# A change to a kernel

A Trainium2 kernel in raw Bass. Each change is traced through the code before it is run; then its result is given, and at the end why.

## The inputs

From the reference program:

~~~python
kernel_name = 'mk_decoder_preln_d4_seqx_r4_55d34e'
~~~

The reference program's inputs, by name, type and shape:

~~~text
x: float32 [8, 100, 256]
ctx_1024: float32 [8, 361, 256]
ctxb_2048x8: float32 [8, 361, 8]
mask_Bx1x1xS2_if1: int32 [8, 1, 1, 361]
mask_BxSxS2_bk0: bool [8, 100, 361]
L0_attn_w_q: float32 [16, 64, 256]
L0_attn_w_k: float32 [16, 64, 256]
L0_attn_w_v: float32 [16, 64, 256]
L0_attn_w_o: float32 [1024, 256]
L0_xattn_Wq: float32 [256, 256]
L0_xattn_bq: float32 [256]
L0_xattn_Wk: float32 [256, 256]
L0_xattn_bk: float32 [256]
L0_xattn_Wv: float32 [256, 256]
L0_xattn_bv: float32 [256]
L0_xattn_Wo: float32 [256, 256]
L0_xattn_bo: float32 [256]
L0_ffn_Ws1: float32 [256, 128]
L0_ffn_Ws2: float32 [128, 256]
L0_ffn_W1: float32 [8, 256, 128]
L0_ffn_W2: float32 [8, 128, 256]
L0_ffn_Wr: float32 [256, 8]
L1_attn_Wq: float32 [256, 256]
L1_attn_bq: float32 [256]
L1_attn_Wk: float32 [256, 256]
L1_attn_bk: float32 [256]
L1_attn_Wv: float32 [256, 256]
L1_attn_bv: float32 [256]
L1_attn_Wo: float32 [256, 256]
L1_attn_bo: float32 [256]
L1_xattn_Wq: float32 [256, 256]
L1_xattn_bq: float32 [256]
L1_xattn_Wk: float32 [256, 256]
L1_xattn_bk: float32 [256]
L1_xattn_Wv: float32 [256, 256]
L1_xattn_bv: float32 [256]
L1_xattn_Wo: float32 [256, 256]
L1_xattn_bo: float32 [256]
L1_ffn_gate_w: float32 [256, 8]
L1_ffn_gate_b: float32 [8]
L1_ffn_w1: float32 [8, 256, 1024]
L1_ffn_b1: float32 [8, 1024]
L1_ffn_w2: float32 [8, 1024, 256]
L1_ffn_b2: float32 [8, 256]
L1_ffn_ws1: float32 [256, 1024]
L1_ffn_bs1: float32 [1024]
L1_ffn_ws2: float32 [1024, 256]
L1_ffn_bs2: float32 [256]
L2_attn_delta: float32 [256, 2, 1]
L2_attn_alpha: float32 [256, 2, 1]
L2_attn_beta: float32 [256, 2, 1]
L2_attn_gamma: float32 [256, 2]
L2_attn_omega: float32 [256]
L2_xattn_Wq: float32 [256, 256]
L2_xattn_Wkv: float32 [512, 256]
L2_xattn_Wout: float32 [256, 256]
L2_ffn_Wr: float32 [8, 256]
L2_ffn_W1: float32 [8, 256, 1024]
L2_ffn_W2: float32 [8, 1024, 256]
L3_attn_q_c: float32 [64, 256]
L3_attn_beta: float32 [16]
L3_attn_Wq: float32 [256, 256]
L3_attn_bq: float32 [256]
L3_attn_Wk: float32 [256, 256]
L3_attn_bk: float32 [256]
L3_attn_Wv: float32 [256, 256]
L3_attn_bv: float32 [256]
L3_attn_Wo: float32 [256, 256]
L3_attn_bo: float32 [256]
L3_xattn_Wq: float32 [256, 256]
L3_xattn_Wk: float32 [256, 256]
L3_xattn_Wv: float32 [256, 256]
L3_xattn_Wo: float32 [256, 256]
L3_xattn_bo: float32 [256]
L3_ffn_Wg: float32 [256, 256]
L3_ffn_bg: float32 [256]
L3_ffn_We: float32 [8, 256, 256]
L3_ffn_be: float32 [8, 256]
~~~

## The kernel

This version passes the check below. Parts that the changes do not touch are left out, as marked.

~~~python
from contextlib import ExitStack
import numpy as np
import concourse.bass as bass
from concourse import mybir
B, S, E = 8, 100, 256
P = 128
KC = E // P
SKV = 361
CH = 121
NCH = 3
PADKV = CH * NCH
LAST = SKV - CH * (NCH - 1)
EPS = 1e-5
# ... lines 14 to 19 left out
I32 = mybir.dt.int32
# ... lines 21 to 25 left out
        self.nc, self.ctx, self.dram = nc, ctx, dram
        self.x = ctx.enter_context(nc.sbuf_tensor("x", [S, B, E], F32))
        self.ident = ctx.enter_context(nc.sbuf_tensor("ident", [P, P], F32))
        self.stats = ctx.enter_context(nc.sbuf_tensor("stats", [S, B, 6], F32))
        self.moments = ctx.enter_context(nc.sbuf_tensor("moments", [S, B, 2], F32))
        self.std = ctx.enter_context(nc.sbuf_tensor("std", [S, B, 1], F32))
        self.rstd = ctx.enter_context(nc.sbuf_tensor("rstd", [S, B, 1], F32))
        self.wide = ctx.enter_context(nc.psum_tensor("wide", [P, 4, 512], F32))
        self.turned = ctx.enter_context(nc.psum_tensor("turned", [P, 2, 512], F32))
        self.summed = ctx.enter_context(nc.psum_tensor("summed", [P, 2, 512], F32))
        self.tiles = None
        self.sems = []
    def sem(self, name):
        self.sems.append(self.nc.alloc_semaphore(name=name))
# ... lines 40 to 49 left out
def load_weights(sp, net, pairs, loaded):
    for tile, source in pairs:
        sp.dma_start(tile, source).then_inc(loaded, 16)
    return 16 * len(pairs)
# ... lines 54 to 64 left out
def norm_stats_scalar(act, net, var_ready, std_ready):
    act.wait_ge(var_ready, 1)
    act.activation(net.std[:], net.std[:], ACT.Sqrt).then_inc(std_ready, 1)
def normalise(dve, net, out, b):
    return dve.tensor_scalar(out, net.x[:, b, :], net.moments[:, b, 0:1], net.rstd[:, b, :],
                             ALU.subtract, ALU.mult)
def keep_busy(pe, net, count):
    for _ in range(count):
        pe.matmul(net.summed[:, 1, 0:P], net.ident[:], net.ident[:], start=True, stop=True)
# ... lines 74 to 79 left out
class Context:
    def __init__(self, net, ctx, name):
        self.tile = ctx.enter_context(net.nc.sbuf_tensor(name, [P, B, KC, SKV], F32))
        self.parts = ((0, 2), (2, 5), (5, B))
        self.loaded = [net.nc.alloc_semaphore(name=f"{name}_loaded{n}") for n in range(len(self.parts))]
    def load(self, sp, net, which=(0, 1, 2)):
# ... lines 86 to 89 left out
        for (b0, _), loaded in zip(self.parts, self.loaded):
            if b0 == b:
                engine.wait_ge(loaded, 16)
class RowTiles:
    def __init__(self, net, ctx, name):
        self.kt = ctx.enter_context(net.nc.sbuf_tensor(name + "_kt", [P, 2, B, KC, PADKV], F32))
        self.q4 = ctx.enter_context(net.nc.sbuf_tensor(name + "_q4", [P, 2, B, KC, S], F32))
class Ahead:
    KEYS = [("k", b, m) for b in range(B) for m in range(KC)]
    V_PARTS = ((0, 2), (2, NCH))
    def __init__(self, net, ctx):
        self.net = net
        self.kt = ctx.enter_context(net.nc.sbuf_tensor("ahead_kt", [P, B, KC, SKV], F32))
        self.v = ctx.enter_context(net.nc.sbuf_tensor("ahead_v", [CH, B, NCH, E], F32))
        self.wk = ctx.enter_context(net.nc.sbuf_tensor("ahead_wk", [P, KC, E], F32))
        self.wv = ctx.enter_context(net.nc.sbuf_tensor("ahead_wv", [P, KC, E], F32))
# ... lines 106 to 111 left out
    def project(self, pe, what, u):
        kind, b, i = what
        bank, ctxt = self.bank(u), self.net.context.tile
# ... lines 115 to 118 left out
        for c in range(*self.V_PARTS[i]):
            at = (c - self.V_PARTS[i][0]) * E
# ... lines 121 to 124 left out
    def copy(self, act, what, u):
        kind, b, i = what
        bank = self.bank(u)
# ... lines 128 to 136 left out
class Soon:
    KEYS = [(b, m) for b in range(B) for m in range(KC)]
# ... lines 139 to 144 stand in the diff
        self.net = net
        self.wk, self.wv = sb("wk", [P, KC, E]), sb("wv", [P, KC, E])
        self.bk, self.bv = sb("bk", [P, KC]), sb("bv", [P, E])
# ... lines 148 to 155 stand in the diff
        sp.dma_start(self.bk[:], dram["l1x_bk"]).then_inc(self.keys_loaded, 16)
        sp.dma_start(self.wv[:], dram["l1x_wv"]).then_inc(self.values_loaded, 16)
# ... lines 158 to 172 left out
def l0_attn(net):
    nc, dram = net.nc, net.dram
    H, D = 16, 64
    HD = H * D
    MC = HD // P
    PAIRS = B // 2
    OCTETS = 2 * B
    PS = 2 * S
    J = MC // 2
    HALF = HD // 2
    order = [("xt", 0, 0)]
# ... lines 184 to 186 left out
        pair, at = divmod(o, 4)
# ... lines 188 to 206 left out
    RING = 3
    with ExitStack() as ctx:
        def sb(name, shape, dt=F32):
            return ctx.enter_context(nc.sbuf_tensor("l0a_" + name, shape, dt))
        wq, wk, wv = (sb(n, [P, KC, HD]) for n in ("wq", "wk", "wv"))
        wo = sb("wo", [P, MC, E])
        causal = sb("causal", [S, S])
        xn = sb("xn", [S, 2, 2, E])
        xt = sb("xt", [P, 2, KC, PS])
        qt, kt = sb("qt", [P, 2, MC, PS]), sb("kt", [P, 2, MC, PS])
# ... lines 217 to 223 left out
        sem = {n: net.sem("l0a_" + n) for n in (
            "x0_loaded", "x1_loaded", "ident_loaded", "qk0_loaded", "qk1_loaded", "causal_loaded", "wv_loaded", "wo_loaded",
            "var_ready", "std_ready", "xn_ready", "unit_psum", "unit0_free", "unit1_free", "unit2_free",
            "s_psum", "s_taken", "s_ready", "e_ready", "p_ready", "pt_psum", "pt_ready", "y_psum", "y_ready")}
        unit_free = [sem[f"unit{i}_free"] for i in range(RING)]
        scored, turned, weighed = net.wide[0:S, 0:2, 0:J * S], net.turned[0:S, :, 0:J * S], net.summed[:, 1, 0:J * S]
        ring = (net.wide[:, 2, :], net.wide[:, 3, :], net.summed[:, 0, :])
# ... lines 231 to 238 left out
                sp.dma_start(net.ident[:], dram["ident"]).then_inc(sem["ident_loaded"], 16)
# ... lines 240 to 259 left out
                        pe.wait_ge(sem["xn_ready"], n + 1)
# ... lines 261 to 370 left out
                    act.wait_ge(sem["var_ready"], n + 1)
                    act.activation(net.std[:, b0:b1], net.std[:, b0:b1], ACT.Sqrt).then_inc(sem["std_ready"], 1)
# ... lines 373 to 398 left out
                pool.wait_ge(sem["xn_ready"], 1)
# ... lines 400 to 417 left out
                def normal(pair):
                    if pair >= 2:
                        wait_written(dve, ("xt", pair - 2, 0))
                    for a in range(2):
                        last = normalise(dve, net, xn[:, pair % 2, a, :], 2 * pair + a)
                    last.then_inc(sem["xn_ready"], 1)
                def moments(b0, b1):
                    for b in range(b0, b1):
                        dve.bn_stats(net.stats[:, b, :], net.x[:, b, :])
                    dve.drain()
                    for b in range(b0, b1):
                        dve.bn_aggr(net.moments[:, b, :], net.stats[:, b, :])
                    dve.drain()
                    dve.tensor_scalar(net.std[:, b0:b1], net.moments[:, b0:b1, 1:2], EPS, None, ALU.add).then_inc(sem["var_ready"], 1)
                def invert(b0, b1, ready):
                    dve.wait_ge(sem["std_ready"], ready)
# ... lines 434 to 459 left out
def cross_attn16(net, name, rope=False, biases=False, key_mask=False, fresh=False, spread=False):
    nc, dram = net.nc, net.dram
    H, D, V, Q = 16, 16, 32, 4
    W = D + 1
    NQ = H // Q
    QUADS = B * NQ
    SCALE = D ** -0.5
    R = 32
    MASKED = -2.0 ** 100
    TURN = (2, 3, 0, 1)
    LOW = 400
    HALF = B // 2
    COLS = HALF * S
    GROUPS = tuple((b, b + 2) for b in range(0, B, 2)) if spread else ((0, 2), (2, 4), (4, B))
    ctxt = None if fresh else net.context.tile
    kt, q4 = net.tiles.kt, net.tiles.q4
# ... lines 476 to 488 stand in the diff
        if rope:
            cos, sin = sb("cos", [P, SKV]), sb("sin", [P, SKV])
        bo = sb("bo", [S, E]) if name + "_bo" in dram else None
        if key_mask:
            maskrow = sb("maskrow", [B, KC, PADKV])
# ... lines 494 to 500 stand in the diff
        pt = pt[0:CH, 0:2 * Q * NCH * S].rearrange("p (h c s) -> p h c s", h=2 * Q, c=NCH)
        q2 = sb("q2", [P, 2, S])
        v1 = net.soon.v1 if spread else net.given.v1 if fresh else sb("v1", [CH, B, NCH, H * W + V - W])
# ... lines 504 to 508 left out
        sem = {n: net.sem(name + "_" + n) for n in (
            "wk_loaded", "wv_loaded", "wq_loaded", "wo_loaded", "rope_loaded", "words_loaded", "row_loaded",
            "var_ready", "std_ready", "ones_ready", "q4_clear", "kt_clear", "mask_ready", "mask_stored", "valid_ready",
            "unit_psum", "unit0_free", "unit1_free", "unit2_free", "unit3_free", "xn_ready", "xt_ready", "some_ready", "moved", "rotated",
            "v_psum", "v_ready", "k_ready", "q_ready", "kt0_spread", "kt1_spread", "kt2_spread", "q0_spread", "q1_spread",
            "kt0_pool", "kt1_pool", "kt2_pool", "q0_pool", "q1_pool", "mask_spread",
            "s_psum", "m_ready", "mt_psum", "q2_ready", "t_even", "t_odd", "p_ready", "w_psum", "sums_ready",
            "back_psum", "y_ready", "yt_psum", "yt_ready", "out_psum", "out_done")}
        unit_free = [sem[f"unit{i}_free"] for i in range(4)]
        kt_spread = net.soon.kt_spread if spread else [sem[f"kt{i}_spread"] for i in range(len(GROUPS))]
        q_spread = [sem[f"q{i}_spread"] for i in range(2)]
# ... lines 520 to 523 left out
        wide = net.wide
        scored = (net.turned[:, 0, :], net.turned[:, 1, :], net.summed[:, 0, :], net.summed[:, 1, :])
        v_bank = (net.turned, net.summed)
        SPREAD = 16 * (P // D) // (1 if fresh else 2)
        order = []
# ... lines 529 to 539 left out
        def freed(bank):
            return sum(u % 4 == bank for u in range(UNITS))
# ... lines 542 to 554 left out
        with nc.Block() as block:
            @block.sync
            def _(sp):
                if not fresh:
                    load_weights(sp, net, [(wk[:], dram[name + "_wk"])] + ([(bk[:], dram[name + "_bk"])] if biases else []), sem["wk_loaded"])
                if rope:
                    load_weights(sp, net, [(cos[:], dram["rope_cos"]), (sin[:], dram["rope_sin"])], sem["rope_loaded"])
                if not fresh:
                    load_weights(sp, net, [(wv[:], dram[name + "_wv"])] + ([(bv[:], dram[name + "_bv"] if rope else dram[name + "_bv"].partition_broadcast(P))] if biases else []),
# ... lines 564 to 570 stand in the diff
                if key_mask:
                    sp.wait_ge(sem["mask_ready"], 1)
                    sp.dma_start(dram_mask, maskrow[:]).then_inc(sem["mask_stored"], 16)
                    sp.wait_ge(sem["mask_stored"], 16)
                    for jj in range(2):
                        sp.dma_start(kt[W::R, jj], dram_mask.partition_broadcast(Q)).then_inc(sem["mask_spread"], 16)
                def spread_queries(half):
                    if fresh and half == 0:
                        sp.wait_ge(sem["q4_clear"], 1)
                    sp.wait_ge(sem["q_ready"], KC * (half + 1))
                    for j in range(0, P // D, 1 if fresh else 2):
                        to = R * (j % Q) + 1
                        sp.dma_start(q4[to:to + D, j // Q, half * HALF:(half + 1) * HALF], qt[j * D:(j + 1) * D, half * HALF:(half + 1) * HALF]).then_inc(q_spread[half], 16)
                def spread_keys(group):
                    b0, b1 = GROUPS[group]
                    if fresh:
                        sp.wait_ge(sem["kt_clear"], b1 // 2)
                    else:
                        sp.wait_ge(sem["kt_clear"], 1)
                        sp.wait_ge(sem["k_ready"], KC * b1)
                    for j in range(0, P // D, 1 if fresh else 2):
                        to = R * (j % Q) + 1
# ... lines 593 to 607 stand in the diff
                    bank = wide[:, u % 4, :]
# ... lines 609 to 614 left out
                        pe.wait_ge(sem["valid_ready"], 1)
                        last = pe.matmul(bank[:, 0:B * NCH], ones[:], valid[:], start=True, stop=True)
                    elif kind == "x":
                        pe.wait_ge(sem["xn_ready"], 2 * b + 2)
# ... lines 619 to 627 left out
                def values(b):
                    if b >= 2:
                        pe.wait_ge(v_free, b - 1)
                    for c in range(NCH):
                        bank = v_bank[c // 2][0:rows_of(c), b % 2, (c % 2) * E:(c % 2 + 1) * E]
# ... lines 633 to 635 left out
                def score(n, pair):
                    b, g = n // NQ, n % NQ
                    if pair == 0 and g == 0:
                        for group, (b0, _) in enumerate(GROUPS):
                            if b == b0:
# ... lines 641 to 647 stand in the diff
                    if n >= 1:
                        pe.wait_ge(sem["m_ready"], 2 * (n - 1) + pair + 1)
                    for i in (2 * pair, 2 * pair + 1):
                        pe.matmul(wide[0:S, i, 0:SKV], q4[R * i:R * (i + 1), g % 2, b, g // 2, :], kt[R * i:R * (i + 1), g % 2, b, g // 2, 0:SKV],
# ... lines 652 to 677 left out
                    last.then_inc(sem["w_psum"], 1)
# ... lines 679 to 701 left out
                def project_context():
                    pe.wait_ge(sem["wk_loaded"], 32 if biases else 16)
                    for t in range(B):
# ... lines 705 to 718 left out
                        if t in (2, 3):
                            if t == 2:
# ... lines 721 to 737 stand in the diff
                    pe.wait_ge(sem["row_loaded"], 16)
                score(0, 0)
                score(0, 1)
                if not fresh:
# ... lines 742 to 745 left out
                pe.wait_ge(sem["ones_ready"], 1)
# ... lines 747 to 759 left out
                for b in range(B + 2):
# ... lines 761 to 764 left out
                    if b >= 2:
# ... lines 766 to 773 stand in the diff
                    u = unit["k", b, m]
                    act.wait_ge(sem["unit_psum"], u + 1)
                    if biases:
                        act.activation(kd[:, b, m, 0:SKV], wide[:, u % 4, 0:SKV], ACT.Identity, bias=bk[:, m:m + 1]).then_inc(unit_free[u % 4], 1)
                    else:
                        act.activation(kd[:, b, m, 0:SKV], wide[:, u % 4, 0:SKV], ACT.Copy).then_inc(unit_free[u % 4], 1)
# ... lines 780 to 791 left out
                for t in range(B):
                    if rope and t == 1:
                        values(0)
                    if not rope and not fresh:
                        for m in range(KC):
                            keys(t, m)
# ... lines 798 to 804 stand in the diff
                def exps(n, turns):
                    for j in turns:
                        h = Q * n + j
                        act.wait_ge(t_psum[j % 2], h // 2 + 1)
                        if n >= 2:
                            act.wait_ge(sem["w_psum"], n - 1)
                        act.activation(pt[:, h % 8], scored[j][0:CH, 0:NCH * S].rearrange("s (c t) -> s c t", c=NCH), ACT.Exp).then_inc(sem["p_ready"], 1)
# ... lines 812 to 822 left out
                    act.wait_ge(sem["w_psum"], n + 1)
# ... lines 824 to 837 left out
            def _(pool):
                def spare_values():
                    pool.memset(v1[:, :, :, H * W:], 0.0)
                    pool.memset(v1[:, :, :, 0:H * W].rearrange("s b c (h w) -> s b c h w", w=W)[:, :, :, :, D:W], 1.0).then_inc(sem["ones_ready"], 1)
# ... lines 842 to 850 left out
                if fresh:
# ... lines 852 to 858 stand in the diff
                if fresh and not spread:
                    for pair in range(1, B // 2):
                        pool.memset(kt[:, :, 2 * pair:2 * pair + 2], -1.0)
# ... lines 862 to 877 left out
                    pool.drain().then_inc(sem["q_ready"], KC)
                def spread_queries(half):
                    pool.wait_ge(sem["q_ready"], KC * (half + 1))
                    for j in range(1, P // D, 2):
                        to = R * (j % Q) + 1
                        pool.dma_start(q4[to:to + D, j // Q, half * HALF:(half + 1) * HALF], qt[j * D:(j + 1) * D, half * HALF:(half + 1) * HALF]).then_inc(q_pool[half], 16)
                def spread_keys(group):
                    b0, b1 = GROUPS[group]
                    pool.wait_ge(sem["k_ready"], KC * b1)
                    for j in range(1, P // D, 2):
                        to = R * (j % Q) + 1
# ... lines 889 to 906 left out
            def _(dve):
                def rotate(kind, b):
                    n = place_of[kind, b]
                    if n >= 2:
                        dve.wait_ge(sem["rotated"], n - 1)
                    for m in range(KC):
                        u = unit[kind, b, m]
                        dve.wait_ge(sem["unit_psum"], u + 1)
                        if kind == "k":
                            got, shift, at = wide[:, u % 4, 0:SKV], bk[:, m:m + 1], slice(0, SKV)
                            by_cos, by_sin = cos[:], sin[:]
                            to_cos, to_sin = with_cos[:, n % 2, m, 0:SKV], with_sin[:, n % 2, m, 0:SKV]
                        else:
                            got, shift, at = wide[:, u % 4, 0:COLS].rearrange("p (b s) -> p b s", b=HALF), bq[:, m:m + 1], slice(0, COLS)
                            by_cos, by_sin = (t[:, 0:S].unsqueeze(1).broadcast_to([P, HALF, S]) for t in (cos, sin))
                            to_cos, to_sin = (t[:, n % 2, m].rearrange("p (b s) -> p b s", b=HALF) for t in (with_cos, with_sin))
                        dve.scalar_tensor_tensor(out=to_sin, in0=got, scalar=shift, in1=by_sin, op0=ALU.add, op1=ALU.mult)
# ... lines 924 to 953 stand in the diff
                    for c in range(NCH):
                        last = dve.tensor_copy(values_of(b, c), values_psum(b, c))
                    last.then_inc(v_free, 1)
                def queries(half, m):
                    u = unit["q", half, m]
                    got = wide[:, u % 4, 0:COLS].rearrange("p (b s) -> p b s", b=HALF)
                    dve.wait_ge(sem["unit_psum"], u + 1)
                    dst = qt[:, half * HALF:(half + 1) * HALF, m, :]
                    if biases:
                        dve.tensor_scalar(dst, got, bq[:, m:m + 1], SCALE, ALU.add, ALU.mult).then_inc(unit_free[u % 4], 1)
                    else:
                        dve.tensor_scalar(dst, got, SCALE, None, ALU.mult).then_inc(unit_free[u % 4], 1)
                    dve.drain().then_inc(sem["q_ready"], 1)
                for t in range(B):
# ... lines 968 to 974 left out
                    if key_mask and t == 1:
                        u = unit["some", 0, 0]
                        dve.wait_ge(sem["unit_psum"], u + 1)
# ... lines 978 to 984 stand in the diff
                            for m in range(KC):
                                queries(t - 2, m)
                def highest(n, pair):
                    dve.wait_ge(sem["s_psum"], Q * n + 2 * pair + 2)
                    dve.tensor_reduce(mx[:, n % 2, :].rearrange("s (i r) -> s i r", r=R)[:, 2 * pair:2 * pair + 2, 0:1],
                                      wide[0:S, 2 * pair:2 * pair + 2, 0:SKV], X_AX, ALU.max).then_inc(sem["m_ready"], 1)
# ... lines 991 to 1040 left out
    nc, dram = net.nc, net.dram
    D = 64
    SCALE = D ** -0.5
    HALF = B // 2
# ... lines 1045 to 1047 left out
    order = [("x", a, 0) for a in range(HALF)] + [("q", half, m) for half in range(2) for m in range(KC)]
# ... lines 1049 to 1053 left out
        def sb(n, shape, dt=F32):
            return ctx.enter_context(nc.sbuf_tensor("l2x_" + n, shape, dt))
        wq, wo = (sb(n, [P, KC, E]) for n in ("wq", "wo"))
        words = sb("words", [S, B, dram["query_mask"].shape[-1]], I32)
        bias = sb("bias", [S, B, SKV])
        xn = sb("xn", [S, B, E])
        xt, qt = sb("xt", [P, KC, B, S]), sb("qt", [P, KC, B, S])
# ... lines 1061 to 1066 left out
        sem = {n: net.sem("l2x_" + n) for n in (
            "wq_loaded", "wo_loaded", "words_loaded", "var_ready", "std_ready", "cleared", "xn_ready",
            "unit_psum", "unit0_free", "unit1_free", "unit2_free", "unit3_free", "s_psum", "m_ready", "e_ready", "p_ready", "t_psum", "pt_ready",
            "y_psum", "yt_ready", "out_psum", "out_done")}
        unit_free = [sem[f"unit{i}_free"] for i in range(RING)]
        ring = (net.wide[:, 2, :], net.wide[:, 3, :], net.summed[:, 0, :], net.summed[:, 1, :])
# ... lines 1073 to 1097 left out
                        pe.wait_ge(sem["xn_ready"], 2 * b + 2)
# ... lines 1099 to 1143 left out
                pe.wait_ge(sem["wq_loaded"], 16)
# ... lines 1145 to 1162 left out
                norm_stats_scalar(act, net, sem["var_ready"], sem["std_ready"])
# ... lines 1164 to 1209 left out
                norm_stats_vector(dve, net, sem["var_ready"], sem["std_ready"])
                for b in range(B):
                    normalise(dve, net, xn[:, b, :], b).then_inc(sem["xn_ready"], 1)
# ... lines 1213 to 1293 left out
        def sb(n, shape, dt=F32):
            return ctx.enter_context(nc.sbuf_tensor("l0f_" + n, shape, dt))
# ... lines 1296 to 1417 left out
def l1_attn(net):
    nc, dram = net.nc, net.dram
    H, D, V, Q, R = 16, 16, 32, 4, 32
    W = D + 1
    NQ = H // Q
    HALF = B // 2
    SQ = 3
    KT = P // D
    soon = net.soon
# ... lines 1427 to 1432 stand in the diff
        wqk, wv, wo = sb("wqk", [P, KC, 2 * E]), sb("wv", [P, KC, E]), sb("wo", [P, KC, E])
        bqk, bv, bo = sb("bqk", [S, 2 * E]), sb("bv", [S, E]), sb("bo", [S, E])
        headmask = sb("headmask", [P, 2])
        pairs = [(wqk[:], dram["l1a_wqk"]), (wv[:], dram["l1a_wv"]), (wo[:], dram["l1a_wo"]), (headmask[:], dram["headmask2"]),
# ... lines 1437 to 1439 left out
        xn = sb("xn", [S, 2, E])
        scratch = sb("scratch", [P, 2 * Q * NQ * S])
        xt = scratch[:, 0:KC * B * S].rearrange("p (k b s) -> p k b s", k=KC, b=B)
        sq = scratch[0:S, KC * B * S:KC * B * S + SQ * 2 * E].rearrange("s (n e) -> s n e", n=SQ)
        num, den = (scratch[0:S, i * Q * NQ * S:(i + 1) * Q * NQ * S].rearrange("s (i j t) -> s i j t", i=Q, j=NQ) for i in range(2))
        qk = sb("qk", [S, B, 2 * E])
        unit = sb("unit", [S, 2 * E])
        norm = sb("norm", [S, B, 2 * H])
# ... lines 1448 to 1454 stand in the diff
        y = sb("y", [S, 2, H, D])
        yt = sb("yt", [P, 2, KC, S])
        sem = {n: net.sem("l1a_" + n) for n in (
# ... lines 1458 to 1469 stand in the diff
            @block.sync
            def _(sp):
# ... lines 1472 to 1482 stand in the diff
                    b, m = soon.KEYS[u]
# ... lines 1484 to 1568 left out
                def project(b):
                    pe.wait_ge(sem["yt_ready"], b + 1)
# ... lines 1571 to 1576 stand in the diff
                for b in range(B):
                    turn_x(b)
# ... lines 1579 to 1584 left out
                    if b >= B - 2:
                        turn_qk(b - B + 2)
# ... lines 1587 to 1599 stand in the diff
                    if 1 <= n <= B:
                        project_values(n - 1, 0)
# ... lines 1602 to 1604 left out
                        turn_qk(n + 2)
                    if 1 <= n <= B:
# ... lines 1607 to 1612 stand in the diff
                    b, m = soon.KEYS[u]
                    act.wait_ge(sem["k_psum"], u + 1)
                    if u >= AHEAD and u % (2 * KC) == 0:
                        act.wait_ge(soon.kt_spread[b // 2 - 2], 16 * KT)
                    act.activation(soon.kd[:, b % soon.SLOTS, m, 0:SKV], key_bank(u), ACT.Identity, bias=soon.bk[:, m:m + 1]).then_inc(sem["k_taken"], 1)
# ... lines 1618 to 1670 left out
                act.preload_act_table_set("natural_log_exp_and_others")
# ... lines 1672 to 1682 stand in the diff
            @block.gpsimd
            def _(pool):
                def mask(b):
                    pool.wait_ge(sem["qkt_ready"], b + 1)
                    if b >= 2:
                        pool.wait_ge(sem["cos_psum"], Q * (b - 1))
                    for m in range(KC):
                        last = pool.tensor_tensor(qm[:, b % 2, m], qkt[:, b % 2, m, :].unsqueeze(1).broadcast_to([P, 2, S]),
                                                  headmask[:].unsqueeze(2).broadcast_to([P, 2, S]), ALU.mult)
                    last.then_inc(sem["qm_ready"], 1)
                def gate(b):
                    for i, (c0, c1) in enumerate(soon.V_PARTS):
                        pool.wait_ge(sem["v_taken"], 2 * b + i + 1)
                        for c in range(c0, c1):
                            rows = soon.rows_of(c)
                            pool.tensor_tensor(soon.heads(b, c), soon.heads(b, c),
                                               soon.gates[0:rows, b * NCH + c:b * NCH + c + 1].unsqueeze(2).broadcast_to([rows, H, D]), ALU.mult)
# ... lines 1700 to 1718 stand in the diff
            def _(dve):
                norm_stats_vector(dve, net, sem["var_ready"], sem["std_ready"])
                for b in range(B):
                    if b >= 2:
                        dve.wait_ge(sem["xt_psum"], b - 1)
                    normalise(dve, net, xn[:, b % 2, :], b).then_inc(sem["xn_ready"], 1)
# ... lines 1725 to 1792 left out
                dve.wait_ge(sem["gate_exp"], 1)
# ... lines 1794 to 1807 stand in the diff
                        weights(n, 0)
# ... lines 1809 to 1812 left out
                    if 1 <= n <= B:
# ... lines 1814 to 1819 stand in the diff
    nc, dram = net.nc, net.dram
# ... lines 1821 to 1823 left out
    NT = (TOP * B * S + NE * (P - 1)) // P
    MOST = -(-B * S // P)
# ... lines 1826 to 1836 left out
    with ExitStack() as ctx:
        def sb(n, shape, dt=F32):
            return ctx.enter_context(nc.sbuf_tensor("l1f_" + n, shape, dt))
# ... lines 1840 to 1844 left out
        tiles, partition, steps = sb("tiles", [P, NT]), sb("partition", [P, NT]), sb("steps", [P, MOST])
# ... lines 1846 to 2161 left out
        def sb(n, shape, dt=F32):
            return ctx.enter_context(nc.sbuf_tensor("l2a_" + n, shape, dt))
# ... lines 2164 to 2288 left out
        def sb(n, shape, dt=F32):
            return ctx.enter_context(nc.sbuf_tensor("l2f_" + n, shape, dt))
# ... lines 2291 to 2575 left out
        def sb(n, shape, dt=F32):
            return ctx.enter_context(nc.sbuf_tensor("l3a_" + n, shape, dt))
# ... lines 2578 to 2974 left out
        def sb(n, shape, dt=F32):
            return ctx.enter_context(nc.sbuf_tensor("l3f_" + n, shape, dt))
# ... lines 2977 to 3052 left out
                def normal(b, slot, first):
                    if not first:
                        dve.wait_ge(sem["xt_psum"], b - 1)
                    normalise(dve, net, xn[:, slot, :], b).then_inc(sem["xn_ready"], 1)
# ... lines 3057 to 3233 left out
~~~

## The check

Each version is built for the chip and then run in the instruction-level simulator with its race detector on. The run must end, and the outputs must be finite and agree with the reference within bounds. A version can fail by a data race, a semaphore race, a deadlock, NaN or inf, wrong values, a read of memory that it has not written, or a refusal by the build. The simulator fills memory that was never written with NaN and refuses most reads of bytes that still belong to an earlier tile. The race detector takes semaphore waits and drains, with what follows from them, as order. Queue order serves between TensorE's matmuls and transposes, except in the row-tile case below; on another engine it does not order a compute instruction's write after an earlier compute instruction's read, whatever the distance. It also counts as data races, when nothing orders them, two engines on one PSUM bank and 32-partition quadrant, reads included; two matmuls from different row tiles of one tiling mode into one bank and quadrant; and two Pool instructions in which different Q7 cores both read or both write the same 16 partitions, the cores being counted from each operand's start partition. A wait on an engine's compute instruction covers its earlier compute instructions. Most reads of SBUF or PSUM bytes last written under another tensor's name are refused, padding included.

## Change 1, to the kernel above

~~~diff
--- before.py
+++ after.py
@@ -139,6 +139,7 @@
     V_PARTS = ((0, 2), (2, NCH))
     SLOTS = 4
     WIDTH = 16 * 17 + 32 - 17
+    QUERIES = ((0, 4), (4, 7), (7, B))
     def __init__(self, net, ctx):
         def sb(name, shape):
             return ctx.enter_context(net.nc.sbuf_tensor("soon_" + name, shape, F32))
@@ -148,8 +149,10 @@
         self.energy, self.gates = sb("energy", [CH, B * NCH, 8]), sb("gates", [CH, B * NCH])
         self.kd = sb("kd", [P, self.SLOTS, KC, PADKV])
         self.v1 = sb("v1", [CH, B, NCH, self.WIDTH])
+        self.late_qt = sb("late_qt", [P, B // 2, KC, S])
         self.keys_loaded, self.values_loaded, self.energy_loaded = (net.nc.alloc_semaphore(name=f"soon_{n}_loaded") for n in ("keys", "values", "energy"))
         self.kt_spread = [net.nc.alloc_semaphore(name=f"soon_kt{n}_spread") for n in range(B // 2)]
+        self.q_spread = [net.nc.alloc_semaphore(name=f"soon_q{n}_spread") for n in range(len(self.QUERIES))]
     def load(self, sp):
         dram = self.net.dram
         sp.dma_start(self.wk[:], dram["l1x_wk"]).then_inc(self.keys_loaded, 16)
@@ -476,13 +479,13 @@
     with ExitStack() as ctx:
         def sb(n, shape, dt=F32):
             return ctx.enter_context(nc.sbuf_tensor(name + "_" + n, shape, dt))
-        wk, wv, wq, wo = (None if fresh and n in ("wk", "wv") else sb(n, [P, KC, E]) for n in ("wk", "wv", "wq", "wo"))
+        wk, wv, wq, wo = (None if spread and n == "wq" or fresh and n in ("wk", "wv") else sb(n, [P, KC, E]) for n in ("wk", "wv", "wq", "wo"))
         kd = None if spread else net.given.kd if fresh else sb("kd", [P, B, KC, PADKV])
         both = sb("both", [P, 2 * B * KC * S])
         xt = both[:, 0:B * KC * S].rearrange("p (k b s) -> p k b s", k=KC, b=B)
         qt = both[:, B * KC * S:2 * B * KC * S].rearrange("p (b k s) -> p b k s", k=KC, b=B)
         sums = both[:].rearrange("p (b g s) -> p b g s", b=B, g=NQ)
-        if biases:
+        if rope:
             bq = sb("bq", [P, KC])
         if rope:
             bk, bv = sb("bk", [P, KC]), sb("bv", [P, KC])
@@ -494,7 +497,7 @@
             dram_mask = nc.dram_tensor(name + "_mask", (B, KC, PADKV), F32).ap()
             valid = sb("valid", [CH, B * NCH])
             ones, some = sb("ones", [CH, P]), sb("some", [P, B])
-        xn = sb("xn", [S, B, E])
+        xn = None if spread else sb("xn", [S, B, E])
         pt = sb("pt", [P, 3 * 2 * KC * COLS] if rope else [P, 2 * Q * NCH * S])
         if rope:
             with_cos, with_sin, moved = (pt[:, i * 2 * KC * COLS:(i + 1) * 2 * KC * COLS].rearrange("p (u m s) -> p u m s", u=2, m=KC) for i in range(3))
@@ -564,7 +567,8 @@
                                  sem["wv_loaded"])
                 if key_mask:
                     load_weights(sp, net, [(maskrow[:].bitcast(I32), dram["key_mask"]), (valid[:].bitcast(I32), dram["key_words"].rearrange("p b c -> p (b c)"))], sem["words_loaded"])
-                load_weights(sp, net, [(wq[:], dram[name + "_wq"])] + ([(bq[:], dram[name + "_bq"])] if biases else []), sem["wq_loaded"])
+                if not spread:
+                    load_weights(sp, net, [(wq[:], dram[name + "_wq"])] + ([(bq[:], dram[name + "_bq"])] if biases else []), sem["wq_loaded"])
                 if not fresh:
                     load_weights(sp, net, [(q4[W::R], dram["mask_on" if key_mask else "mask_off"])], sem["row_loaded"])
                 load_weights(sp, net, [(wo[:], dram[name + "_wo"])] + ([(bo[:], dram[name + "_bo"].partition_broadcast(S))] if bo is not None else []), sem["wo_loaded"])
@@ -593,15 +597,14 @@
                         sp.dma_start(kt[to:to + D, j // Q, b0:b1], kd[j * D:(j + 1) * D, b0:b1]).then_inc(kt_spread[group], 16)
                 if not spread:
                     spread_keys(0)
-                spread_queries(0)
-                if not spread:
+                    spread_queries(0)
                     spread_keys(1)
-                spread_queries(1)
-                if not spread:
+                    spread_queries(1)
                     spread_keys(2)
             @block.tensor
             def _(pe):
-                keep_busy(pe, net, 18 if fresh else 12)
+                if not spread:
+                    keep_busy(pe, net, 18 if fresh else 12)
                 def project(what):
                     u = unit[what]
                     kind, b, m = what
@@ -641,7 +644,11 @@
                                 pe.wait_ge(kt_spread[group], SPREAD)
                                 if not fresh:
                                     pe.wait_ge(kt_pool[group], SPREAD)
-                    if pair == 0 and g == 0 and b % HALF == 0:
+                    if pair == 0 and g == 0 and spread:
+                        for group, (b0, _) in enumerate(net.soon.QUERIES):
+                            if b == b0:
+                                pe.wait_ge(net.soon.q_spread[group], SPREAD)
+                    elif pair == 0 and g == 0 and b % HALF == 0:
                         pe.wait_ge(q_spread[b // HALF], SPREAD)
                         if not fresh:
                             pe.wait_ge(q_pool[b // HALF], SPREAD)
@@ -721,17 +728,18 @@
                                 pe.wait_ge(sem["wq_loaded"], 32 if biases else 16)
                             for m in range(KC):
                                 project(("q", t - 2, m))
-                if fresh:
+                if fresh and not spread:
                     for a in range(HALF):
                         project(("x", a, 0))
                     pe.wait_ge(sem["wq_loaded"], 32 if biases else 16)
                     for half in range(2):
                         for m in range(KC):
                             project(("q", half, m))
-                else:
+                elif not fresh:
                     project_context()
-                for bank in range(4):
-                    pe.wait_ge(unit_free[bank], freed(bank))
+                if not spread:
+                    for bank in range(4):
+                        pe.wait_ge(unit_free[bank], freed(bank))
                 if key_mask:
                     pe.wait_ge(sem["mask_spread"], 32)
                 if not fresh:
@@ -766,8 +774,9 @@
                         project_y(b - 2)
             @block.scalar
             def _(act):
-                norm_stats_scalar(act, net, sem["var_ready"], sem["std_ready"])
-                act.preload_act_table(ACT.Exp)
+                if not spread:
+                    norm_stats_scalar(act, net, sem["var_ready"], sem["std_ready"])
+                    act.preload_act_table(ACT.Exp)
                 if rope:
                     act.wait_ge(sem["wk_loaded"], 32)
                 def keys(b, m):
@@ -798,7 +807,7 @@
                     if t == 1:
                         if rope:
                             values(1)
-                        for a in range(HALF):
+                        for a in range(0 if spread else HALF):
                             turned_x(a)
                     if rope and 2 <= t < B - 1:
                         values(t)
@@ -852,7 +861,7 @@
                     pool.drain().then_inc(sem["ones_ready"], 1)
                 else:
                     spare_values()
-                if fresh:
+                if fresh and not spread:
                     pool.wait_ge(sem["xn_ready"], B)
                     pool.memset(q4[:], 0.0)
                     pool.drain().then_inc(sem["q4_clear"], 1)
@@ -924,30 +933,31 @@
                         dve.scalar_tensor_tensor(out=to_cos, in0=got, scalar=shift, in1=by_cos, op0=ALU.add, op1=ALU.mult).then_inc(unit_free[u % 4], 1)
                     dve.drain()
                     dve.stream_shuffle(moved[:, n % 2, :, at], with_sin[:, n % 2, :, at], HALF_TURN).then_inc(sem["moved"], 1)
-                for b in range(B):
-                    dve.bn_stats(net.stats[:, b, :], net.x[:, b, :])
-                dve.drain()
-                for b in range(B):
-                    dve.bn_aggr(net.moments[:, b, :], net.stats[:, b, :])
-                dve.drain()
-                dve.tensor_scalar(net.std[:], net.moments[:, :, 1:2], EPS, None, ALU.add).then_inc(sem["var_ready"], 1)
-                if rope:
-                    dve.wait_ge(sem["wk_loaded"], 32)
-                    dve.wait_ge(sem["rope_loaded"], 32)
-                    rotate("k", 0)
-                dve.wait_ge(sem["std_ready"], 1)
-                dve.reciprocal(net.rstd[:], net.std[:])
-                dve.drain()
-                for b in range(B):
-                    normalise(dve, net, xn[:, b, :], b).then_inc(sem["xn_ready"], 1)
-                if key_mask:
-                    dve.wait_ge(sem["words_loaded"], 32)
-                    dve.wait_ge(sem["ones_ready"], 1)
-                    dve.tensor_scalar(valid[:], valid[:].bitcast(I32), 0.0, None, ALU.not_equal).then_inc(sem["valid_ready"], 1)
-                    dve.tensor_scalar(maskrow[:], maskrow[:].bitcast(I32), 0.0, MASKED, ALU.is_equal, ALU.mult)
-                    dve.drain().then_inc(sem["mask_ready"], 1)
-                if biases:
-                    dve.wait_ge(sem["wq_loaded"], 32)
+                if not spread:
+                    for b in range(B):
+                        dve.bn_stats(net.stats[:, b, :], net.x[:, b, :])
+                    dve.drain()
+                    for b in range(B):
+                        dve.bn_aggr(net.moments[:, b, :], net.stats[:, b, :])
+                    dve.drain()
+                    dve.tensor_scalar(net.std[:], net.moments[:, :, 1:2], EPS, None, ALU.add).then_inc(sem["var_ready"], 1)
+                    if rope:
+                        dve.wait_ge(sem["wk_loaded"], 32)
+                        dve.wait_ge(sem["rope_loaded"], 32)
+                        rotate("k", 0)
+                    dve.wait_ge(sem["std_ready"], 1)
+                    dve.reciprocal(net.rstd[:], net.std[:])
+                    dve.drain()
+                    for b in range(B):
+                        normalise(dve, net, xn[:, b, :], b).then_inc(sem["xn_ready"], 1)
+                    if key_mask:
+                        dve.wait_ge(sem["words_loaded"], 32)
+                        dve.wait_ge(sem["ones_ready"], 1)
+                        dve.tensor_scalar(valid[:], valid[:].bitcast(I32), 0.0, None, ALU.not_equal).then_inc(sem["valid_ready"], 1)
+                        dve.tensor_scalar(maskrow[:], maskrow[:].bitcast(I32), 0.0, MASKED, ALU.is_equal, ALU.mult)
+                        dve.drain().then_inc(sem["mask_ready"], 1)
+                    if biases:
+                        dve.wait_ge(sem["wq_loaded"], 32)
                 dve.wait_ge(sem["ones_ready"], 1)
                 def values(b):
                     dve.wait_ge(sem["v_psum"], b + 1)
@@ -978,7 +988,7 @@
                         dve.tensor_reduce(some[:], wide[:, u % 4, 0:B * NCH].rearrange("p (b c) -> p b c", c=NCH), X_AX, ALU.max).then_inc(unit_free[u % 4], 1)
                         dve.drain()
                         dve.tensor_scalar(some[:], some[:], 0.0, SCALE, ALU.is_gt, ALU.mult).then_inc(sem["some_ready"], 1)
-                    if t in (2, 3):
+                    if t in (2, 3) and not spread:
                         if rope:
                             rotate("q", t - 2)
                         else:
@@ -1427,6 +1437,9 @@
     AHEAD = 8
     KEYS = len(soon.KEYS)
     GROUPS = B // 2
+    QUERIES = soon.QUERIES
+    SCALE = D ** -0.5
+    LOW = 400
     with ExitStack() as ctx:
         def sb(n, shape, dt=F32):
             return ctx.enter_context(nc.sbuf_tensor("l1a_" + n, shape, dt))
@@ -1448,7 +1461,10 @@
         qkt = sb("qkt", [P, 2, 2 * KC, S])
         qm = sb("qm", [P, 2, KC, 2, S])
         v1 = sb("v1", [S, B, H * W + V - W])
-        shift = sb("shift", [S, 1])
+        shift, eps = sb("shift", [S, 1]), sb("eps", [S, 1])
+        bq = sb("bq", [P, KC])
+        xq = wqk[:].rearrange("p k e -> p (k e)")[:, 0:KC * HALF * S].rearrange("p (k b s) -> p k b s", k=KC, b=HALF)
+        early_qt = scratch[:, 0:HALF * KC * S].rearrange("p (b k s) -> p b k s", b=HALF, k=KC)
         wt = net.tiles.q4[0:S].rearrange("s r b k t -> s (r b k t)").rearrange("s (n i j t) -> s n i j t", n=2, i=Q, j=NQ)
         sums = sb("sums", [P, 2, NQ, S])
         rs = sb("rs", [S, H])
@@ -1458,12 +1474,16 @@
             "loaded", "var_ready", "std_ready", "xn_ready", "xt_psum", "xt_ready", "qkv_psum", "qkv_ready", "sq_ready", "sum_ready",
             "root_ready", "qk_ready", "qkt_psum", "qkt_ready", "qm_ready", "cos_psum", "cos_read", "den_ready", "wt_ready", "w_psum", "sums_ready",
             "back_psum", "y_ready", "yt_psum", "yt_ready", "out_psum", "out_done", "cleared", "padded", "x_ready",
+            "moments_ready", "rstd_ready", "xm_ready", "xq_psum", "xq_ready", "wq_loaded", "q_psum", "q_taken", "q_ready", "q4_clear",
             "k_psum", "k_taken", "k_ready", "v_psum", "v_taken", "gate_sum", "gate_exp", "gate_ready")}
         wide, turned, summed = net.wide, net.turned, net.summed
         def bank_and_place(h):
             return (h % 8) // 2, 2 * (h // 8) + h % 2
         def heads(b):
             return v1[:, b, 0:H * W].rearrange("s (h w) -> s h w", w=W)
+        def queries_of(n):
+            b0, b1 = QUERIES[n]
+            return early_qt if n == 0 else soon.late_qt[:, b0 - HALF:b1 - HALF]
         def key_bank(u):
             return wide[:, u % 4, 0:SKV] if u < AHEAD else summed[:, 0, 0:SKV]
         with nc.Block() as block:
@@ -1472,11 +1492,22 @@
                 load_weights(sp, net, pairs, sem["loaded"])
                 sp.wait_ge(sem["padded"], 1)
                 for n in range(GROUPS):
+                    if n == 2:
+                        sp.wait_ge(sem["qkv_psum"], B)
+                        sp.dma_start(wv[:], dram["l1x_wq"]).then_inc(sem["wq_loaded"], 16)
+                        sp.dma_start(bq[:], dram["l1x_bq"]).then_inc(sem["wq_loaded"], 16)
                     sp.wait_ge(sem["k_ready"], 2 * KC * (n + 1))
                     slot = 2 * (n % 2)
                     for j in range(KT):
                         to = R * (j % Q) + 1
                         sp.dma_start(net.tiles.kt[to:to + D, j // Q, 2 * n:2 * n + 2], soon.kd[j * D:(j + 1) * D, slot:slot + 2]).then_inc(soon.kt_spread[n], 16)
+                sp.wait_ge(sem["q4_clear"], 1)
+                for n, (b0, b1) in enumerate(QUERIES):
+                    sp.wait_ge(sem["q_ready"], n + 1)
+                    for j in range(KT):
+                        to = R * (j % Q) + 1
+                        sp.dma_start(net.tiles.q4[to:to + D, j // Q, b0:b1], queries_of(n)[j * D:(j + 1) * D]).then_inc(soon.q_spread[n], 16)
+                sp.wait_ge(soon.q_spread[0], 16 * KT)
             @block.tensor
             def _(pe):
                 def project_keys(u):
@@ -1571,6 +1602,31 @@
                     for k in range(KC):
                         last = pe.matmul(summed[0:S, 1, E:2 * E], yt[:, b % 2, k, :], wo[:, k, :], start=k == 0, stop=k == KC - 1)
                     last.then_inc(sem["out_psum"], 1)
+                def turn_next(b):
+                    if b + 3 < B:
+                        pe.wait_ge(sem["cos_read"], 2 * (b + 3) + 1)
+                    else:
+                        pe.wait_ge(sem["cos_read"], 2 * B)
+                    pe.wait_ge(sem["xm_ready"], b + 1)
+                    if b >= 1:
+                        pe.wait_ge(sem["xq_ready"], b)
+                    for k in range(KC):
+                        last = pe.transpose(wide[:, k, LOW:LOW + S], xn[:, b % 2, k * P:(k + 1) * P], net.ident[0:S, 0:S])
+                    last.then_inc(sem["xq_psum"], 1)
+                def project_queries(n):
+                    b0, b1 = QUERIES[n]
+                    if n == 0:
+                        pe.wait_ge(sem["wq_loaded"], 32)
+                        pe.wait_ge(sem["cos_read"], 2 * B)
+                    pe.wait_ge(sem["xq_ready"], b1)
+                    if n >= 1:
+                        pe.wait_ge(sem["q_taken"], n)
+                    at = b0 % HALF
+                    for m in range(KC):
+                        for k in range(KC):
+                            last = pe.matmul(wide[:, 2 + m, 0:(b1 - b0) * S], wv[:, k, m * P:(m + 1) * P],
+                                             xq[:, k, at:at + b1 - b0, :].rearrange("p b s -> p (b s)"), start=k == 0, stop=k == KC - 1)
+                    last.then_inc(sem["q_psum"], 1)
                 pe.wait_ge(soon.keys_loaded, 32)
                 for u in range(4):
                     project_keys(u)
@@ -1587,13 +1643,15 @@
                 pe.wait_ge(sem["qkv_ready"], B)
                 pe.wait_ge(sem["cleared"], 1)
                 pe.wait_ge(soon.values_loaded, 32)
-                for n in range(B + 3):
+                for n in range(B + 4):
+                    if n >= 4:
+                        turn_next(n - 4)
                     if n < B:
                         cosines(n, 0)
                         project_keys(AHEAD + n)
                     if 1 <= n <= B:
                         weigh(n - 1)
-                    if n >= 3:
+                    if 3 <= n <= B + 2:
                         project(n - 3)
                     if n < B:
                         cosines(n, 1)
@@ -1607,6 +1665,9 @@
                         project_values(n - 1, 1)
                     if 2 <= n <= B + 1:
                         turn_y(n - 2)
+                    for i, (_, b1) in enumerate(QUERIES):
+                        if n == max(b1 + 3, B):
+                            project_queries(i)
             @block.scalar
             def _(act):
                 def copy_keys(u):
@@ -1672,11 +1733,28 @@
                 act.wait_ge(sem["gate_sum"], 1)
                 act.activation(soon.gates[:], soon.gates[:], ACT.Exp, scale=-1.0).then_inc(sem["gate_exp"], 1)
                 act.wait_ge(sem["cleared"], 1)
-                for n in range(B + 3):
-                    if n >= 3:
+                def deviation(b):
+                    act.wait_ge(sem["moments_ready"], b + 1)
+                    act.activation(net.std[:, b, :], net.moments[:, b, 1:2], ACT.Ln, bias=eps[:])
+                    act.drain()
+                    act.activation(net.rstd[:, b, :], net.std[:, b, :], ACT.Exp, scale=-0.5).then_inc(sem["rstd_ready"], 1)
+                def copy_next(b):
+                    act.wait_ge(sem["xq_psum"], b + 1)
+                    if b + 4 < B:
+                        act.wait_ge(sem["cos_psum"], Q * (b + 4) + 2)
+                    if b == HALF:
+                        act.wait_ge(sem["q_psum"], 1)
+                    act.activation(xq[:, :, b % HALF, :], wide[:, 0:KC, LOW:LOW + S], ACT.Copy).then_inc(sem["xq_ready"], 1)
+                for n in range(B + 4):
+                    if 3 <= n <= B + 2:
                         copy_yt(n - 3)
+                    if n >= 4:
+                        copy_next(n - 4)
                     if n < B:
                         scores(n, 0)
+                    if 3 <= n <= B + 2:
+                        deviation(n - 3)
+                    if n < B:
                         scores(n, 1)
                     if n + 2 < B:
                         copy_qkt(n + 2)
@@ -1700,19 +1778,24 @@
                 pool.memset(soon.kd[:, :, :, SKV:PADKV], 0.0)
                 pool.drain().then_inc(sem["padded"], 1)
                 pool.memset(shift[:], 1.1)
+                pool.memset(eps[:], EPS)
                 pool.memset(v1[:, :, H * W:], 0.0)
                 pool.memset(v1[:, :, 0:H * W].rearrange("s b (h w) -> s b h w", w=W)[:, :, :, D:W], 1.0)
                 pool.memset(soon.v1[:, :, :, H * W:], 0.0)
                 pool.memset(soon.v1[:, :, :, 0:H * W].rearrange("s b c (h w) -> s b c h w", w=W)[:, :, :, :, D:W], 1.0).then_inc(sem["cleared"], 1)
                 pool.wait_ge(sem["loaded"], n_loaded)
+                for b in range(2):
+                    mask(b)
                 pool.wait_ge(sem["xn_ready"], B)
                 pool.tensor_tensor(net.x[:], net.x[:], bo[:].unsqueeze(1).broadcast_to([S, B, E]), ALU.add).then_inc(sem["x_ready"], 1)
-                for b in range(2):
-                    mask(b)
                 pool.wait_ge(sem["gate_ready"], 1)
                 for n in range(B):
                     if n + 2 < B:
                         mask(n + 2)
+                    if n == B - 1:
+                        pool.wait_ge(sem["w_psum"], B)
+                        pool.memset(net.tiles.q4[:], 0.0)
+                        pool.drain().then_inc(sem["q4_clear"], 1)
                     gate(n)
                 pool.drain()
             @block.vector
@@ -1794,14 +1877,34 @@
                 dve.tensor_scalar(soon.gates[:], soon.gates[:], 1.0, None, ALU.add)
                 dve.drain()
                 dve.reciprocal(soon.gates[:], soon.gates[:]).then_inc(sem["gate_ready"], 1)
+                def moments(b):
+                    dve.drain()
+                    dve.bn_stats(net.stats[:, b, :], net.x[:, b, :])
+                    dve.drain()
+                    dve.bn_aggr(net.moments[:, b, :], net.stats[:, b, :])
+                    dve.drain().then_inc(sem["moments_ready"], 1)
+                def normal(b):
+                    dve.wait_ge(sem["rstd_ready"], b + 1)
+                    if b >= 2:
+                        dve.wait_ge(sem["xq_psum"], b - 1)
+                    normalise(dve, net, xn[:, b % 2, :], b).then_inc(sem["xm_ready"], 1)
+                def queries(n):
+                    b0, b1 = QUERIES[n]
+                    dve.wait_ge(sem["q_psum"], n + 1)
+                    for m in range(KC):
+                        last = dve.tensor_scalar(queries_of(n)[:, :, m, :], wide[:, 2 + m, 0:(b1 - b0) * S].rearrange("p (b s) -> p b s", s=S), bq[:, m:m + 1], SCALE,
+                                                 ALU.add, ALU.mult)
+                    last.then_inc(sem["q_taken"], 1)
+                    dve.drain().then_inc(sem["q_ready"], 1)
                 dve.wait_ge(sem["x_ready"], 1)
-                for n in range(B + 3):
+                for n in range(B + 4):
                     if n == HALF - 2:
                         inverse(HALF)
                     if 1 <= n <= B:
                         take(n - 1)
-                    if n >= 3:
+                    if 3 <= n <= B + 2:
                         add(n - 3)
+                        moments(n - 3)
                     if n + 2 < B:
                         shorten(n + 2)
                     if n < B:
@@ -1814,6 +1917,13 @@
                         values(n - 1, 1)
                     if n < B:
                         weights(n, 1)
+                    if 3 <= n <= B + 2:
+                        normal(n - 3)
+                    if n == B:
+                        dve.wait_ge(sem["wq_loaded"], 32)
+                    for i, (_, b1) in enumerate(QUERIES):
+                        if n == max(b1 + 3, B):
+                            queries(i)
                 dve.drain()
 @sublayer
 def l1_ffn(net):
~~~

### Trace

1. Hunks in diff order.
- `Soon`: `QUERIES = ((0,4),(4,7),(7,8))`, SBUF `late_qt` [128,4,2,100], three semaphores `q_spread`.
- `cross_attn16` with `spread`: drops `wq`, `bq`, `xn`, the norm, the x/q projections, the `q4` clear and query DMAs. `bq` now exists only if `rope`. `score` waits on `soon.q_spread`.
- `l1_attn` setup: `eps`, `bq`; views `xq` over `wqk` and `early_qt` over `scratch`; new semaphores.
- SP: `l1x_wq` into `wv`, `bq`, then `q4` DMAs.
- PE: `turn_next` in `wide` banks 0-1, columns 400-499; `project_queries` in `wide` banks 2-3. Loop becomes 12 trips.
- ACT: `deviation`, `copy_next`. Pool: `eps`, two masks moved earlier, `q4` clear. DVE: `moments`, `normal`, `queries`.

2. Are the query counts consistent? `KT = 8`, so each `q_spread[n]` receives 8*16 = 128. With fresh and spread, `SPREAD = 16 * 8 // 1 = 128`. `score` waits at b = 0, 4, 7, the group starts. `queries_of` gives `early_qt` for n=0, `late_qt[:,0:3]` for n=1 and `[:,3:4]` for n=2. Source and destination are both [16, nb, 2, 100]. The counts agree.

3. Main-loop schedule. `turn_next(n-4)` runs at n=4..11 for b=0..7. `max(b1+3, 8)` gives `project_queries` at n=8, 10, 11. At n=8 PE needs `xq_ready` 4; `turn_next(4)` already waited for 4. At n=10 it needs 7, and `copy_next(6)` runs at n=10. At n=11 it needs 8 from `copy_next(7)`. Each is produced no later than needed.

4. Can the first trips deadlock? At n=3, ACT's `copy_yt(0)` lets PE run `project(0)`; DVE runs `add(0)` and `moments(0)`; ACT runs `deviation(0)` after `scores(3,0)`; DVE ends with `normal(0)`, so `xm_ready`=1. At n=4 PE turns it, runs `cosines(4,0)`, and `copy_next(0)` needs `cos_psum` 4*4+2=18, reached by that first half. `project(1)` follows without needing `copy_next(0)`. No cycle appears in the printed lines.

5. Is n=8 circular? `copy_next(4)` waits for `q_psum` 1, issued at the end of PE's n=8. Before it PE does `turn_next(4)` (needs `xm_ready` 5 from n=7), `weigh(7)`, `project(5)` (its `copy_yt(5)` precedes `copy_next(4)`) and `turn_y(6)`. DVE's `normal(5)` needs `deviation(5)`, later on ACT, but PE reaches `project_queries(0)` without it. The sums copy that feeds PE's hidden turn is in left-out lines; DVE's `take(n-1)` stands before `normal`. No printed line closes a loop. Does `wq_loaded` wait on this? SP waits only for `qkv_psum` 8 and earlier key groups, so no.

6. PSUM: does the transpose collide? Cosine places cover 4*100 = 400 columns, so 400-499 do not overlap values, yet banks matter: the Trainium skill on PSUM makes bank and quadrant the unit. `turn_next(b)` waits `cos_read >= 2*(b+3)+1`, the first half of cosines n-1. `copy_next` waits for `Q*(b+4)+2`, so PE has finished cosines(n,0) before ACT reads. The cosine body is left out; the diff's counts fit half 0 being banks 0-1. The next `turn_next` waits `xq_ready >= b` before PE writes again. From b=5 the wait is 16. Whether another engine reads the cosines beside ACT is in left-out lines. `project_queries` banks 2-3 follow `cos_read` 16; reuse follows `q_taken`. The widest output is 400 fp32, inside one bank.

7. Overwrites. `wv` is refilled after `qkv_psum` 8, past its last PE read. `xq` takes 800 of 1024 floats of `wqk`; its first write follows `xq_psum`, after all qkv matmuls on PE. The second lap is slot 0 at b=4, guarded by `q_psum` 1; group 1 reads slots 0-2 and group 2 slot 3. `xn` slots: `normal(b)` waits `xq_psum >= b-1`.

8. Does `early_qt` clobber `num`? It covers floats 0-799 of `scratch`; `num` covers 0-1599. DVE order alone would not protect a write after a read. `weigh(7)` on PE precedes `project_queries(0)` and consumes the last weights, and DVE waits `q_psum` 1, which closes it. SP's last `wait_ge(soon.q_spread[0], 16 * KT)` finishes those DMA reads before `scratch` is released. `late_qt` belongs to `soon`, so its DMAs may still run into the next block.

9. `q4` holds `wt`. Pool waits `w_psum` 8, clears, and its drain raises `q4_clear`; SP waits for it before any DMA. One increment per `weigh` fits the call with `n-1`; its line is left out. No mask remains after n=5, so stopping Pool at n=7 delays only `gate(7)`.

10. Norm: `moments` drains before reading x, between `bn_stats` and `bn_aggr`, and before `moments_ready`. ACT drains between `Ln` and `Exp`. The Trainium skill on activation tables puts exp and ln in one set, and copy in every set. `eps` is written before the `cleared` increment ACT waits on. exp(-0.5*ln(var+eps)) is the right rstd. `rstd`'s old readers on DVE precede `moments_ready`.

11. Moved masks: they need `qkt_ready` 2, which PE and ACT produce before their main loops, while DVE's `x_ready` wait stands just before its own loop. No dependency on x is visible.

12. Space in `l1_attn`: net 9024; `Soon` 48360; tiles 59264; printed l1a tensors about 69112; context 23104. The sum is 208864 bytes plus about 130 of rounding, against about 212,800. That leaves about 4 KB; left-out allocations could alter it.

13. Removed block in the cross sublayer: `xn`, `wq` and `bq` are used in the printed lines only under disabled branches; waits on `unit_free`, `wq_loaded` and `q4_clear` go with them. `xn_ready` is no longer raised there, and the printed Pool wait for it is disabled too.

14. Forecast: the riskiest new access is `early_qt` over `num`, closed by `dve.wait_ge(sem["q_psum"], n + 1)` after `weigh(7)`; next is `copy_next` in a cosine bank, closed by its `cos_psum` wait. No certain fault was found; narrow space and left-out readers remain. A pass is expected.

Verdict before the run: it passes the check (chance of passing: 77 in 100).

### Result

The version passed the check.

## Why change 1 passed

A near version failed with a data race:

~~~text
RaceCondition: Single-core race (core 0)
WRITE(l1x_bo) without proper synchronization with prior op READ(l1a_scratch) that updates soon_q0_spread to 16, but this WRITE only waited on soon_q0_spread >= 0 since its last clear or decrement (17 increments before that are not counted). Both are SDMA packets (numbered per (queue, engine) ring, over the whole run, in the order their producers registered them): prior is packets on HWDGE queue of SP (qSPDynamicHW) engines 0,1,2,3,4,5,6,7,8,9,10,11,12,13,14,15 (#115 on engine 0); current is packets on HWDGE queue of SP (qSPDynamicHW) engines 0,1,2,3,4,5,6,7,8,9 (#140 on engine 0): the two DMAs [cut]
[cut]
~~~

From that version to this one:

~~~diff
--- before.py
+++ after.py
@@ -150,4 +150,5 @@
         self.kd = sb("kd", [P, self.SLOTS, KC, PADKV])
         self.v1 = sb("v1", [CH, B, NCH, self.WIDTH])
+        self.late_qt = sb("late_qt", [P, B // 2, KC, S])
         self.keys_loaded, self.values_loaded, self.energy_loaded = (net.nc.alloc_semaphore(name=f"soon_{n}_loaded") for n in ("keys", "values", "energy"))
         self.kt_spread = [net.nc.alloc_semaphore(name=f"soon_kt{n}_spread") for n in range(B // 2)]
@@ -1464,5 +1465,5 @@
         bq = sb("bq", [P, KC])
         xq = wqk[:].rearrange("p k e -> p (k e)")[:, 0:KC * HALF * S].rearrange("p (k b s) -> p k b s", k=KC, b=HALF)
-        qt = scratch[:, 0:B * KC * S].rearrange("p (b k s) -> p b k s", b=B, k=KC)
+        early_qt = scratch[:, 0:HALF * KC * S].rearrange("p (b k s) -> p b k s", b=HALF, k=KC)
         wt = net.tiles.q4[0:S].rearrange("s r b k t -> s (r b k t)").rearrange("s (n i j t) -> s n i j t", n=2, i=Q, j=NQ)
         sums = sb("sums", [P, 2, NQ, S])
@@ -1481,4 +1482,7 @@
         def heads(b):
             return v1[:, b, 0:H * W].rearrange("s (h w) -> s h w", w=W)
+        def queries_of(n):
+            b0, b1 = QUERIES[n]
+            return early_qt if n == 0 else soon.late_qt[:, b0 - HALF:b1 - HALF]
         def key_bank(u):
             return wide[:, u % 4, 0:SKV] if u < AHEAD else summed[:, 0, 0:SKV]
@@ -1503,5 +1507,6 @@
                     for j in range(KT):
                         to = R * (j % Q) + 1
-                        sp.dma_start(net.tiles.q4[to:to + D, j // Q, b0:b1], qt[j * D:(j + 1) * D, b0:b1]).then_inc(soon.q_spread[n], 16)
+                        sp.dma_start(net.tiles.q4[to:to + D, j // Q, b0:b1], queries_of(n)[j * D:(j + 1) * D]).then_inc(soon.q_spread[n], 16)
+                sp.wait_ge(soon.q_spread[0], 16 * KT)
             @block.tensor
             def _(pe):
@@ -1888,5 +1893,5 @@
                     dve.wait_ge(sem["q_psum"], n + 1)
                     for m in range(KC):
-                        last = dve.tensor_scalar(qt[:, b0:b1, m, :], wide[:, 2 + m, 0:(b1 - b0) * S].rearrange("p (b s) -> p b s", s=S), bq[:, m:m + 1], SCALE,
+                        last = dve.tensor_scalar(queries_of(n)[:, :, m, :], wide[:, 2 + m, 0:(b1 - b0) * S].rearrange("p (b s) -> p b s", s=S), bq[:, m:m + 1], SCALE,
                                                  ALU.add, ALU.mult)
                     last.then_inc(sem["q_taken"], 1)
~~~

The place most likely to break is the release of `scratch` when `l1_attn` ends. The `q4` DMAs read the projected queries there, and the next sublayer's tensors may take the same bytes.

In the near version all queries stood in `scratch` (`qt`, 1600 floats per partition) and SP ended without a wait. The message pairs the READ of `l1a_scratch` that raises `soon_q0_spread` with the WRITE of `l1x_bo`, which had waited only on `soon_q0_spread >= 0`. That write is SP's `load_weights(sp, net, [(wo[:], dram[name + "_wo"])] + ...)` in the cross sublayer. SP reaches it before PE's wait on `q_spread` in `score` can help.

The rule is on the skill's DMA page: nothing orders DMAs across the 16 engines, so one queue does not order two DMAs whose shared bytes ride different engines (the message prints engines 0 to 15 for the READ and 0 to 9 for the WRITE), and the full completion count, not a part of it, shows that a DMA has ended.

Here `sp.wait_ge(soon.q_spread[0], 16 * KT)` waits for 128, all eight DMAs of group 0, the one group left in `scratch`. Groups 1 and 2 read `soon.late_qt`, which the cross sublayer still holds and, in the printed lines, never writes, so they may run on. Keeping all groups in `scratch` and waiting for all three was not run.

On a chip. No chip run of this version is shown, and a pass in the simulator leaves that open.

The trace in hindsight. Step 8 decided it: it names the final SP wait that "finishes those DMA reads before `scratch` is released", and that `late_qt` belongs to `soon`. Step 14 ranks `early_qt` over `num` first instead.

Step 5 is false in "SP waits only for `qkv_psum` 8 and earlier key groups": SP also waits for `padded` 1. Pool raises that early, so the conclusion stands.

Recounted and right: 128 increments per group, trips 8, 10 and 11, and 208864 bytes.

The pass settles the space doubt of step 12, the hidden sums copy of step 5 and the cosine readers of step 6, as the checker sees them. Steps 5, 6, 8, 9 and 12 rested partly on left-out lines.

To carry over. When a sublayer's last DMAs read scratch memory that is released at its end, check that the queue issuing the next tensor's loads waits for their full completion count or is ordered behind another engine's wait for it, or that the source outlives the sublayer. Order on one DMA queue is no substitute when, as here, the two DMAs do not run on the same engines (0 to 15 against 0 to 9).
